# A change to a kernel

A Trainium2 kernel in Tile for eight cores. Each change is traced through the code before it is run; then its result is given, and at the end why.

## The inputs

The reference program's inputs, by name, type and shape, before any split over the cores:

~~~text
L0_attn_a_x: bfloat16 [2, 2048, 256]
L0_attn_a_w_qkv: bfloat16 [256, 768]
L0_attn_a_w_out: bfloat16 [256, 256]
L0_attn_a_pos_bias: bfloat16 [44, 16]
L0_attn_a_scale_embed: bfloat16 [44, 16]
L0_attn_a_if_gain: bfloat16 [16]
L0_attn_b_Wqkv: bfloat16 [256, 768]
L0_attn_b_Wo: bfloat16 [256, 256]
L0_ffn_W1: bfloat16 [8, 1024, 256]
L0_ffn_b1: bfloat16 [8, 1024]
L0_ffn_W2: bfloat16 [8, 256, 1024]
L0_ffn_b2: bfloat16 [8, 256]
~~~

## The kernel

This version passes the check below. Parts that the changes do not touch are left out, as marked.

~~~python
import numpy as np
import ml_dtypes
import concourse.bass as bass
from concourse import mybir
BF = mybir.dt.bfloat16
F32 = mybir.dt.float32
AF = mybir.ActivationFunctionType
ALU = mybir.AluOpType
GROUP = [list(range(8))]
DIAG = [128, 96, 384]
EPS = 1e-5
LO, HI = 1e-26, 1e26
def input_shard_spec():
    w = ("core_a", "core_b", "hbm")
    return {
        "L0_ffn_W1": (w, None, None),
        "L0_ffn_b1": (w, None),
        "L0_ffn_W2": (w, None, None),
        "L0_ffn_b2": (w, None),
    }
def _consts():
    p = np.arange(128)
# ... lines 23 to 35 left out
BANKS = [[0, 1, 2], [3, 4, 10], [5, 6, 7], [8, 9]]
def _rope():
    inv = 1.0 / 10000.0 ** (np.arange(0, 16, 2, dtype=np.float32) / 16)
    fr = np.outer(np.arange(2048, dtype=np.float32), inv)
    emb = np.concatenate([fr, fr], -1)
    e = np.arange(128) % 16
    tab = np.stack([np.cos(emb).T[e], np.sin(emb).T[e]], 1)
    return tab.reshape(128, 2, 4, 512).transpose(2, 0, 1, 3)
def kernel(tc, ins, outs):
# ... lines 45 to 70 left out
    with tc.sbuf_pool(name="per", bufs=1) as per, tc.sbuf_pool(name="wk", bufs=2) as wk, \
            tc.psum_pool(name="psm", bufs=1) as psm, \
            tc.tile_pool(name="dr", bufs=1, space=bass.MemoryType.DRAM) as dr:
        cnt = [0]
        state = {"mm": [6, 7, 0, 1], "i": 0}
        def bank(b, shape, dt=F32):
            cnt[0] += 1
            return psm.tile(shape, dt, name=f"ps{cnt[0]}", offset=2048 * b)
        def mm(shape, dt=F32):
            l = state["mm"]
            state["i"] += 1
            return bank(l[state["i"] % len(l)], shape, dt)
        def AP(t, dims):
            return bass.AP(tensor=t.tensor, offset=t.offset, ap=[list(t.ap[0])] + dims)
        xb = per.tile([128, 7, 256], BF, name="xb")
# ... lines 86 to 91 left out
        flg = per.tile([128, 2], F32, name="flg")
        nc.sync.dma_start(out=flg[:], in_=flag_dram[bass.ds(pid, 1), :, :].rearrange("o p c -> (o p) c"))
        cb = per.tile([128, n], BF, name="cb")
        nc.scalar.dma_start(out=cb[:], in_=cb_dram[:, :])
        wa = per.tile([128, 2, 768], BF, name="wa")
        nc.scalar.dma_start(out=wa[:], in_=ins["L0_attn_a_w_qkv"].rearrange("(k p) n -> p k n", p=128))
        sem_in = per.tile([44, 16], BF, name="sem_in")
        nc.scalar.dma_start(out=sem_in[:], in_=ins["L0_attn_a_scale_embed"][:, :])
        warm = per.tile([1, 1], F32, name="warm")
        nc.vector.memset(warm[:], 0.0)
        nc.scalar.activation(warm[:], warm[:], AF.Exp)
        pbx = per.tile([11, 4, 32], BF, name="pbx")
        nc.vector.memset(pbx[:], 0.0)
        pb_d = ins["L0_attn_a_pos_bias"]
        for par in range(2):
            nc.sync.dma_start(out=pbx[5 * par:5 * par + 5, :, 0:16], in_=pb_d[0:40, :].rearrange("(g j u) h -> u g j h", g=5, u=2)[par])
        nc.sync.dma_start(out=pbx[10:11, :, 0:16], in_=pb_d[40:44, :].rearrange("(o j) h -> o j h", o=1))
        ind = per.tile([11, 4, 3], BF, name="ind")
        nc.sync.dma_start(out=ind[:], in_=ind_dram[:, :, :])
        gain = per.tile([16, 1], BF, name="gain")
        nc.sync.dma_start(out=gain[:], in_=ins["L0_attn_a_if_gain"].rearrange("(a b) -> a b", b=1))
        z = wk.tile([128, 2688], BF, name="Ph", bufs=3)
        nc.gpsimd.memset(z[:], 0.0)
        Dm = [dr.tile([128, 2688], BF, name=f"Dm{i}") for i in range(4)]
        Dh = dr.tile([40, 1280], BF, name="Dh")
        nc.sync.dma_start(out=Dh[:, :], in_=z[0:40, 0:1280])
        nc.sync.dma_start(out=Dm[0][:, :], in_=z[:])
        w12 = wk.tile([128, 2, 2048], BF, name="every")
# ... lines 120 to 123 left out
        wo_raw = per.tile([128, 2, 256], BF, name="wo_raw")
        nc.sync.dma_start(out=wo_raw[:], in_=ins["L0_attn_a_w_out"].rearrange("(k p) n -> p k n", p=128))
        b1n = per.tile([8, 128], BF, name="b1n")
        nc.sync.dma_start(out=b1n[:], in_=ins["L0_ffn_b1"].rearrange("g (k p) -> (g k) p", p=128))
        b2 = per.tile([1, 256], BF, name="b2")
        nc.sync.dma_start(out=b2[:], in_=ins["L0_ffn_b2"][:, :])
        wbq = per.tile([128, 2, 768], BF, name="wbq")
        nc.sync.dma_start(out=wbq[:], in_=ins["L0_attn_b_Wqkv"].rearrange("(k p) n -> p k n", p=128))
        tabs = per.tile([128, 2, 512], BF, name="tabs")
        nc.sync.dma_start(out=tabs[:], in_=rope_dram[bass.ds(pid & 3, 1), :, :, :].rearrange("o p s t -> (o p) s t"))
        wob = per.tile([128, 2, 256], BF, name="wob")
# ... lines 135 to 137 left out
        def C(k):
            return cb[:, offs[k][0]:offs[k][1]]
        ident = C("ident")
        nhalf = per.tile([128, 8], F32, name="nhalf")
        nc.vector.memset(nhalf[:], -0.5)
        ones1 = per.tile([1, 168], BF, name="ones1")
        nc.vector.memset(ones1[:], 1.0)
        zrow = per.tile([1, 272], BF, name="zrow")
        nc.vector.memset(zrow[:], 0.0)
        onec = per.tile([128, 1], BF, name="onec")
        nc.vector.memset(onec[:], 1.0)
        kT = per.tile([128, 2, 896], BF, name="kT")
        qe = per.tile([128, 2, 600], BF, name="qe")
        qo = per.tile([128, 2, 600], BF, name="qo")
# ... lines 152 to 154 left out
        VB = [per.tile([128, 4, 16, 17], BF, name=f"VB{c}") for c in range(4)]
        V = per.tile([128, 12, 16, 17], BF, name="V")
        nc.gpsimd.memset(V[:, :, :, 16:17], 1.0)
        for c in range(4):
            nc.gpsimd.memset(VB[c][:, :, :, 16:17], 1.0)
        pmf = per.tile([128, 2], F32, name="pmf")
        nc.gpsimd.tensor_copy(pmf[:], C("pmask"))
        okt = per.tile([128, 8, 16], BF, name="okt")
        x1 = per.tile([128, 4, 256], F32, name="x1")
        x2 = per.tile([128, 4, 256], F32, name="x2")
        M = per.tile([128, 2, 256], BF, name="M")
        bM = per.tile([1, 256], BF, name="bM")
        woa = per.tile([128, 2, 256], BF, name="woa")
        def ln_stats(xs, nb, nm):
            st = wk.tile([128, nb, 6], F32, name="st" + nm)
            mv = wk.tile([128, nb, 2], F32, name="mv" + nm)
            for b in range(nb):
                nc.vector.bn_stats(st[:, b, :], xs(b))
            for b in range(nb):
                nc.vector.bn_aggr(mv[:, b, :], st[:, b, :])
            ve = wk.tile([128, nb], F32, name="ve" + nm)
            nc.vector.tensor_scalar(ve[:], mv[:, :, 1], EPS, None, op0=ALU.add)
            return mv, ve
        def rstd(ve, nb, nm):
            rs = wk.tile([128, nb], F32, name="rs" + nm)
            nc.gpsimd.tensor_tensor(rs[:], ve[:], nhalf[:, 0:nb], op=ALU.pow)
            return rs
        def copy(act, dst, src):
            (nc.scalar.copy if act else nc.vector.tensor_copy)(dst, src)
        xT = per.tile([128, 2, 896], BF, name="xT")
        lnA = {}
        def stats_a(bl, nm):
            mv, ve = ln_stats(lambda b: xb[:, bl[b], :], len(bl), nm)
            rs = rstd(ve, len(bl), nm)
            for i, b in enumerate(bl):
                lnA[b] = (mv[:, i, 0:1], rs[:, i:i + 1])
        def norm_a(bl):
            tps = []
            for b, act in bl:
                xn = wk.tile([128, 256], BF, name="xna", bufs=4)
# ... lines 195 to 204 left out
        def qproj(ct, a, b):
            ps = mm([128, 512])
            for k in range(2):
                nc.tensor.matmul(ps[:, 0:b - a], lhsT=wa[:, k, 128 * ct:128 * ct + 128], rhs=xT[:, k, 384 + a:384 + b], start=(k == 0), stop=(k == 1))
            copy(a > 0, qe[:, ct, 40 + a:40 + b], ps[:, 0:b - a])
            return lambda: nc.scalar.copy(qo[:, ct, 39 + a:39 + b], ps[:, 0:b - a])
        def kproj(ct, a, b, parts):
            ps = mm([128, 512])
            for k in range(2):
                nc.tensor.matmul(ps[:, 0:b - a], lhsT=wa[:, k, 256 + 128 * ct:384 + 128 * ct], rhs=xT[:, k, a:b], start=(k == 0), stop=(k == 1))
            return [lambda u=u, v=v: nc.scalar.copy(kT[:, ct, u:v], ps[:, u - a:v - a]) for (u, v) in parts]
        def vproj(b):
            a, nt = (128 * b, 128) if b < 7 else ((384 - 96 + 128 * (b - 7), 128) if b < 11 else (344, 40))
            ps = mm([128, 256])
            for k in range(2):
                nc.tensor.matmul(ps[0:nt, :], lhsT=xT[:, k, a:a + nt], rhs=wa[:, k, 512:768], start=(k == 0), stop=(k == 1))
            src = ps[0:nt, :].rearrange("p (h d) -> p h d", d=16)
            if b in (0, 1, 2, 7, 11):
                f = 1 if b == 7 else 0
                nc.scalar.activation(V[0:nt, b, :, 0:16], src, AF.Copy, scale=flg[0:nt, f:f + 1])
            else:
                nc.scalar.copy(V[0:nt, b, :, 0:16], src)
        wse = per.tile([128, 2, 44, 16], BF, name="wse")
        def prep_wse():
            sprep = per.tile([44, 8, 16], BF, name="sprep")
# ... lines 230 to 232 left out
            sew = per.tile([128, 44], F32, name="sew")
            def scale():
                nc.vector.tensor_scalar(sew[:], seps[:, 0:44], 1.0, 0.25, op0=ALU.add, op1=ALU.mult)
            def rest():
                for ct in range(2):
                    nc.gpsimd.tensor_tensor(wse[:, ct], AP(C("hmask")[:, 16 * ct:16 * ct + 16], [[0, 44], [1, 16]]), AP(sew[:], [[1, 44], [0, 16]]), op=ALU.mult)
                for b in (0, 1, 2, 7, 11):
                    f = 1 if b == 7 else 0
                    nc.gpsimd.tensor_scalar(V[:, b, :, 16], V[:, b, :, 16], flg[:, f:f + 1], None, op0=ALU.mult)
            return scale, rest
        def prep_ffn():
            w2T = wk.tile([128, 8, 256], BF, name="w2T", bufs=1)
            for o8 in range(8):
                tp = mm([128, 2, 128], BF)
                for k in range(2):
                    nc.tensor.transpose(tp[:, k, :], w2[:, k, 128 * o8:128 * o8 + 128], ident)
                nc.scalar.copy(w2T[:, o8, :].rearrange("p (a b) -> p a b", a=2), tp[:])
            b1p = mm([128, 8], BF)
            nc.tensor.transpose(b1p[:], b1n[:], ident[0:8, 0:8])
            b1T = per.tile([128, 8], BF, name="b1T")
            nc.scalar.copy(b1T[:], b1p[:])
            yield
            for k in range(2):
                ps = mm([128, 256])
                for o8 in range(8):
                    nc.tensor.matmul(ps[:], lhsT=w1[:, o8, 128 * k:128 * k + 128], rhs=w2T[:, o8, :], start=(o8 == 0), stop=(o8 == 7))
                nc.scalar.copy(M[:, k, :], ps[:])
            yield
            ps = mm([1, 256])
            for o8 in range(8):
                nc.tensor.matmul(ps[:], lhsT=b1T[:, o8:o8 + 1], rhs=w2T[:, o8, :], start=(o8 == 0), stop=False)
            nc.tensor.matmul(ps[:], lhsT=ident[0:1, 0:1], rhs=b2[:], start=False, stop=True)
            nc.scalar.copy(bM[:], ps[:])
            grhs = per.tile([16, 2], BF, name="grhs")
            gf = per.tile([16, 1], F32, name="gf")
            nc.gpsimd.tensor_copy(gf[:], gain[:])
            nc.gpsimd.tensor_scalar(grhs[:], C("gmask")[0:16, :], gf[:, 0:1], None, op0=ALU.mult)
            gps = mm([128, 2])
            nc.tensor.matmul(gps[:], lhsT=C("gsel")[0:16, :], rhs=grhs[:], start=True, stop=True)
            gv = per.tile([128, 2], F32, name="gv")
            nc.scalar.copy(gv[:], gps[:])
            for k in range(2):
                nc.scalar.activation(woa[:, k, :], wo_raw[:, k, :], AF.Copy, scale=gv[:, k:k + 1])
        bMb = per.tile([128, 256], F32, name="bMb")
        def prep_bmb():
            ps = mm([128, 256])
            nc.tensor.matmul(ps[:], lhsT=ones1[:, 0:128], rhs=bM[:], start=True, stop=True)
            nc.scalar.copy(bMb[:], ps[:])
        wrot = per.tile([128, 2, 2, 16, 16], BF, name="wrot")
        def prep_wrot():
            for k in range(2):
                src = wbq[:, k, 0:512].rearrange("p (w h d) -> p w h d", d=16, w=2)
                nc.gpsimd.tensor_scalar(wrot[:, k, :, :, 0:8], src[:, :, :, 8:16], -1.0, None, op0=ALU.mult)
                nc.gpsimd.tensor_copy(wrot[:, k, :, :, 8:16], src[:, :, :, 0:8])
        Phs, prods, pts = {}, {}, {}
        Phh = per.tile([40, 80, 16], BF, name="Phh")
        def products(i, ct):
            n0 = 168 if i == 0 else 128
            s_lo = -40 if i == 0 else 128 * i
            d = n0 - 128
            prod = wk.tile([128, 44, 168], BF, name="prod", bufs=3)
            prods[i, ct] = prod
            kd = kT[:, ct, 384 + 128 * i - 128:384 + 128 * i]
            qd = qe[:, ct, 40 + 128 * i:168 + 128 * i]
            if d:
                nc.gpsimd.memset(prod[:, 41:44, 0:d], 0.0)
            nc.gpsimd.tensor_tensor(prod[:, 41:43, d:n0], AP(qd, [[0, 2], [1, 128]]), AP(kd, [[32, 2], [1, 128]]), op=ALU.mult)
            nc.gpsimd.tensor_tensor(prod[:, 43, d:n0], qd, kT[:, ct, 128 * i:128 + 128 * i], op=ALU.mult)
            for par in range(2):
                ns = 21 - par
                qs = (qe, qo)[par][:, ct, s_lo + 40:s_lo + 40 + n0]
                kk = kT[:, ct, 384 + s_lo:384 + s_lo + n0]
                pieces = [(nc.vector, 0, 8), (nc.vector, 8, ns)]
                if ct == 1 and par == 1:
                    pieces = [(nc.gpsimd, 16, 20), (nc.vector, 0, 8), (nc.vector, 8, 16)]
                for (eng, j0, j1) in pieces:
                    eng.tensor_tensor(prod[:, par + 2 * j0:par + 2 * j1 - 1:2, 0:n0],
                                      bass.AP(tensor=qs.tensor, offset=qs.offset + 2 * j0, ap=[list(qs.ap[0]), [2, j1 - j0], [1, n0]]),
                                      AP(kk, [[0, j1 - j0], [1, n0]]), op=ALU.mult)
                    if eng is nc.vector:
                        yield
        SLOTS = [[8 * g + 2 * j for j in range(4)] for g in range(5)] + [[8 * g + 2 * j + 1 for j in range(4)] for g in range(5)] + [[40, 41, 42, 43]]
        scs, pTs = {}, {}
        def scores(i, ct):
            n0 = 168 if i == 0 else 128
            if ct == 0:
                scs[i] = [bank(2 + b, [128, 3, 168]) for b in range(4)]
                pTs[i] = wk.tile([128, 11, 168], BF, name="pT", bufs=1)
                for b in range(4):
                    nc.tensor.matmul(scs[i][b][:].rearrange("p a b -> p (a b)"), lhsT=pbx[:].rearrange("g a b -> g (a b)"), rhs=AP(ind[:, b, :], [[1, 3], [0, 168]]), start=True, stop=False, skip_group_check=True)
            for b, gs in enumerate(BANKS):
                for u, g in enumerate(gs):
                    for j, sl in enumerate(SLOTS[g]):
                        nc.tensor.matmul(scs[i][b][32 * j:32 * j + 16, u, 0:n0], lhsT=wse[:, ct, sl, :], rhs=prods[i, ct][:, sl, 0:n0],
                                         start=False, stop=(ct == 1), skip_group_check=True, tile_position=(0, 32 * j))
                if ct == 1:
                    for u, g in enumerate(gs):
                        if u == 0 and g != gs[-1] and gs[1] == g + 1:
                            m = 3 if gs[-1] == g + 2 else 2
                            nc.scalar.activation(pTs[i][:, g:g + m, 0:n0], scs[i][b][:, 0:m, 0:n0], AF.Exp)
                        elif g == 10:
                            nc.scalar.activation(pTs[i][:, g, 0:n0], scs[i][b][:, u, 0:n0], AF.Exp)
        def scores_late(i):
            pTs[i] = wk.tile([128, 11, 168], BF, name="pT", bufs=1)
            for b, gs in enumerate(BANKS):
                sc = bank(5, [128, 3, 168])
                nc.tensor.matmul(sc[:].rearrange("p a b -> p (a b)"), lhsT=pbx[:].rearrange("g a b -> g (a b)"), rhs=AP(ind[:, b, :], [[1, 3], [0, 168]]), start=True, stop=False, skip_group_check=True)
                for ct in range(2):
                    for u, g in enumerate(gs):
                        for j, sl in enumerate(SLOTS[g]):
                            nc.tensor.matmul(sc[32 * j:32 * j + 16, u, 0:128], lhsT=wse[:, ct, sl, :], rhs=prods[i, ct][:, sl, 0:128],
                                             start=False, stop=(ct == 1), skip_group_check=True, tile_position=(0, 32 * j))
                m = 2 if gs[-1] == 10 else len(gs)
                nc.scalar.activation(pTs[i][:, gs[0]:gs[0] + m, 0:128], sc[:, 0:m, 0:128], AF.Exp)
                if m < len(gs):
                    nc.scalar.activation(pTs[i][:, 10, 0:128], sc[:, m, 0:128], AF.Exp)
                yield
        def to_keys(i, bks=(0, 1), act=True):
            jobs = [("m", 40 if i == 0 else 0, 128, bks)]
            if i == 0:
                jobs.append(("h", 0, 40, (6, 7)))
            todo = []
            for (nm, lo, nt, bb) in jobs:
                pts[i, nm] = pt = wk.tile([nt, 704], BF, name="pt" + nm)
                tp = [bank(b_, [128, 8, 4, 32], BF) for b_ in bb]
                for u, gs in enumerate(([0, 1, 2, 3, 4, 10], [5, 6, 7, 8, 9])):
                    for v, g in enumerate(gs):
                        nc.tensor.transpose(tp[u][0:nt, v].rearrange("p a b -> p (a b)"), pTs[i][:, g, lo:lo + nt], ident)
                copy(act, AP(pt[:], [[128, 5], [32, 4], [1, 16]]), tp[0][0:nt, 0:5, :, 0:16])
                copy(act, AP(pt[:, 640:704], [[16, 4], [1, 16]]), tp[0][0:nt, 5, :, 0:16])
                copy(act, AP(pt[:, 16:704], [[128, 5], [32, 4], [1, 16]]), tp[1][0:nt, 0:5, :, 0:16])
                hold = Phh
                if nm == "m":
                    hold = Phs[i] = wk.tile([128, 168, 16], BF, name="Ph", bufs=3)
                todo.append((Dm[i][:, :] if nm == "m" else Dh[:, :], 2688 if nm == "m" else 1280, pt, nt, hold))
            for (dram, pitch, pt, nt, hold) in todo:
                sk = bass.AP(tensor=dram.tensor, offset=dram.offset, ap=[[pitch + 16, nt], [1, 656]])
                nc.sync.dma_start(out=sk, in_=pt[0:nt, 0:656])
            for (dram, pitch, pt, nt, hold) in todo:
                nc.sync.dma_start(out=hold[:].rearrange("p t h -> p (t h)"), in_=dram)
        xg = per.tile([128, 4, 2, 128], BF, name="xg")
        def attn_out(src, wo, xres, xdst, nm, bk, act, ok=None):
            rec = wk.tile([128, 16], F32, name="rec" + nm)
            nc.vector.reciprocal(rec[:], src[:, :, 16])
            at = wk.tile([128, 16, 16], BF, name="at" + nm)
            nc.vector.tensor_tensor(at[:], src[:, :, 0:16], AP(rec[:], [[1, 16], [0, 16]]), op=ALU.mult)
            if ok is not None:
                cl = wk.tile([128, 16], F32, name="cl")
                nc.vector.tensor_scalar(cl[:], rec[:], LO, HI, op0=ALU.max, op1=ALU.min)
                nc.vector.tensor_tensor(okt[:, ok], cl[:], rec[:], op=ALU.is_equal)
            yield
            tp = bank(bk, [128, 2, 128], BF)
            for k in range(2):
                nc.tensor.transpose(tp[:, k, :], at[:, 8 * k:8 * k + 8, :].rearrange("p a b -> p (a b)"), ident)
            aT = wk.tile([128, 2, 128], BF, name="aT" + nm)
            copy(act, aT[:], tp[:])
            yield
            ps = bank(bk, [128, 256])
            for k in range(2):
                nc.tensor.matmul(ps[:], lhsT=aT[:, k, :], rhs=wo[:, k, :], start=(k == 0), stop=(k == 1))
            nc.vector.tensor_tensor(xdst, ps[:], xres, op=ALU.add)
        def ffn_blk(x, dst, nm, bk, act):
            mv, ve = ln_stats(lambda b: x, 1, nm)
            xc = wk.tile([128, 256], BF, name="xc" + nm)
            nc.vector.tensor_scalar(xc[:], x, mv[:, 0, 0:1], None, op0=ALU.subtract)
            rs = rstd(ve, 1, nm)
            x1b = wk.tile([128, 256], F32, name="xb" + nm)
            nc.gpsimd.tensor_tensor(x1b[:], x, bMb[:], op=ALU.add)
            yield
            tp = bank(bk, [128, 2, 128], BF)
            for k in range(2):
                nc.tensor.transpose(tp[:, k, :], xc[:, 128 * k:128 * k + 128], ident)
            xT_ = wk.tile([128, 2, 128], BF, name="fT" + nm)
            copy(act, xT_[:], tp[:])
            yield
            ps = bank(bk, [128, 256])
            for k in range(2):
                nc.tensor.matmul(ps[:], lhsT=xT_[:, k, :], rhs=M[:, k, :], start=(k == 0), stop=(k == 1))
            nc.vector.scalar_tensor_tensor(out=dst, in0=ps[:], scalar=rs[:, 0:1], in1=x1b[:], op0=ALU.mult, op1=ALU.add)
        QM = per.tile([128, 4, 2, 2, 128], BF, name="QM")
        KT = [per.tile([128, 4, 2, 128], BF, name=f"KT{c}") for c in range(4)]
        acc = [per.tile([128, 16, 17], F32, name=f"acc{q}") for q in range(4)]
        accd = set()
        arrived = {}
        def gather(dst, src):
            with tc.collective(replica_groups=GROUP, shared_outs=[dst[:]], sems=1) as cc:
                (recv,) = cc.sems
                cc.remote_dma_broadcast_einops(dst[:], src, remote_sem=recv, repeat="R p f -> S p R f")
                cc.wait_inc(recv, 16, acquire=[dst[:]])
        def rope_mm(c, w, bk):
            ps = bank(bk, [128, 2, 2, 128])
            for ct in range(2):
                for k in range(2):
                    o_ = 256 * w + 128 * ct
                    nc.tensor.matmul(ps[:, 0, ct, :], lhsT=wbq[:, k, o_:o_ + 128], rhs=xg[:, c, k, :], start=(k == 0), stop=(k == 1))
                for k in range(2):
                    nc.tensor.matmul(ps[:, 1, ct, :], lhsT=wrot[:, k, w, 8 * ct:8 * ct + 8, :].rearrange("p a b -> p (a b)"),
                                     rhs=xg[:, c, k, :], start=(k == 0), stop=(k == 1))
            return ps
        def rope_ew(c, ps, dst):
            m_ = wk.tile([128, 2, 2, 128], BF, name="ropem")
            for s in range(2):
                nc.vector.tensor_tensor(m_[:, s], ps[:, s], AP(tabs[:, s, 128 * c:128 * c + 128], [[0, 2], [1, 128]]), op=ALU.mult)
            nc.vector.tensor_tensor(dst, m_[:, 0], m_[:, 1], op=ALU.add)
        def chain(i):
            bk = 6 + i % 2
            Wd = wk.tile([128, 3, 16, 17], BF, name="Wd")
            for di in range(3):
                vb = {0: 2, 1: 7, 2: 0}[di] + i
                pp_ = pts[i, "m"][:, 656 + 16 * di:672 + 16 * di]
                nc.gpsimd.tensor_tensor(Wd[:, di], V[:, vb], AP(pp_, [[1, 16], [0, 17]]), op=ALU.mult)
            yield
            o = bank(bk, [128, 16, 17])
            of = o[:].rearrange("p h e -> p (h e)")
            for di in range(3):
                nc.tensor.matmul(of, lhsT=ident, rhs=Wd[:, di].rearrange("p h e -> p (h e)"), start=(di == 0), stop=False, skip_group_check=True)
            for h in range(16):
                if i == 0:
                    nc.tensor.matmul(o[0:40, h, :], lhsT=Phh[:, 40:80, h], rhs=V[0:40, 11, h, :], start=False, stop=False, skip_group_check=True)
                else:
                    nc.tensor.matmul(o[0:40, h, :], lhsT=Phs[i - 1][:, 128:168, h], rhs=V[:, 2 + i, h, :], start=False, stop=False, skip_group_check=True)
            for h in range(16):
                nc.tensor.matmul(o[:, h, :], lhsT=Phs[i][:, 0:128, h], rhs=V[:, 3 + i, h, :], start=False, stop=(h == 15), skip_group_check=True)
            yield
            yield from post(i, o, i)
        def post(i, o, ok=None):
            bk = 6 + i % 2
            act = i == 0
            yield from attn_out(o, woa, xb[:, 3 + i, :], x1[:, i, :], "A", bk, act, ok)
            yield from ffn_blk(x1[:, i, :], x2[:, i, :], "f", bk, act)
            mv, ve = ln_stats(lambda b: x2[:, i, :], 1, "g")
            rs = rstd(ve, 1, "g")
            yield
            xn = wk.tile([128, 256], BF, name="xng")
            nc.vector.tensor_scalar(xn[:], x2[:, i, :], mv[:, 0, 0:1], rs[:, 0:1], op0=ALU.subtract, op1=ALU.mult)
            yield
            tp = bank(bk, [128, 2, 128], BF)
            for k in range(2):
                nc.tensor.transpose(tp[:, k, :], xn[:, 128 * k:128 * k + 128], ident)
            copy(act, xg[:, i], tp[:])
            yield
            kv = wk.tile([128, 512], BF, name="kv")
            every = wk.tile([128, 8, 512], BF, name="every")
            ps = rope_mm(i, 1, bk)
            psv = bank(0 if i == 0 else 5, [128, 256])
            for k in range(2):
                nc.tensor.matmul(psv[:], lhsT=xg[:, i, k, :], rhs=wbq[:, k, 512:768], start=(k == 0), stop=(k == 1))
            rope_ew(i, ps, kv[:, 0:256].rearrange("p (a b) -> p a b", a=2))
            copy(act, kv[:, 256:512], psv[:])
            arrived[i] = every
            gather(every, kv[:])
            yield
            ps = rope_mm(i, 0, 1 if i == 0 else bk)
            qr = wk.tile([128, 2, 128], BF, name="qr")
            rope_ew(i, ps, qr[:])
            for par in range(2):
                nc.vector.tensor_scalar(QM[:, i, :, par, :], qr[:], pmf[:, par:par + 1], None, op0=ALU.mult)
        base = nc.s_assert_within(pidv & 4, 0, 4, skip_runtime_bounds_check_because="only bit 2 is kept")
        def unpack(c):
            nc.vector.tensor_copy(KT[c][:].rearrange("p s a t -> p s (a t)"), arrived[c][:, bass.ds(base, 4), 0:256])
            nc.vector.tensor_copy(VB[c][:, :, :, 0:16], arrived[c][:, bass.ds(base, 4), 256:512].rearrange("p s (h d) -> p s h d", d=16))
        stn = [0]
        def bpass(q, ks):
            O = None
            tiles = [(c, ct, gp, sp) for c in ks for ct in range(2) for gp in range(2) for sp in range(2)]
            pend = []
            def flush(c, ct, gp, sp, pt, last):
                nonlocal O
                if O is None:
                    O = bank(4, [128, 16, 17])
                    nc.tensor.matmul(O[:].rearrange("p h e -> p (h e)"), lhsT=ones1[:, 0:128], rhs=zrow[:], start=True, stop=False, skip_group_check=True)
                for u in range(2):
                    for s in range(2):
                        for par in range(2):
                            h = 8 * ct + 2 * (2 * gp + u) + par
                            nc.tensor.matmul(O[:, h, :], lhsT=pt[:, u, s, par, :], rhs=VB[c][:, 2 * sp + s, h, :],
                                             start=False, stop=(last and u + s + par == 3), skip_group_check=True)
            for (c, ct, gp, sp) in tiles:
                st = bank(2 * (stn[0] % 2), [128, 2, 2, 2, 128])
                stn[0] += 1
                for s in range(2):
                    for u in range(2):
                        p0 = 32 * (2 * gp + u)
                        nc.tensor.matmul(st[:, u, s], lhsT=KT[c][p0:p0 + 32, 2 * sp + s, ct, :],
                                         rhs=QM[p0:p0 + 32, q, ct], start=True, stop=True)
                pt = wk.tile([128, 2, 2, 2, 128], BF, name="pb", bufs=4)
                nc.scalar.activation(pt[:], st[:], AF.Exp, scale=0.25)
                pend.append((c, ct, gp, sp, pt))
                if len(pend) > 2:
                    flush(*pend.pop(0), False)
                yield
            while pend:
                flush(*pend.pop(0), len(pend) == 0)
            if q in accd:
                nc.vector.tensor_tensor(acc[q][:], O[:], acc[q][:], op=ALU.add)
            else:
                nc.vector.tensor_copy(acc[q][:], O[:])
                accd.add(q)
            yield
        def tail(q, fast=True):
            bk = 6 + q % 2
            act = q == 3
            x3 = wk.tile([128, 256], F32, name="x3")
            yield from attn_out(acc[q], wob, x2[:, q, :], x3[:], "B", bk, act, 4 + q if fast else None)
            w = 258 if fast and q == 3 else 256
            fin = wk.tile([128, 258], BF, name="fin")
            if w > 256:
                nc.gpsimd.memset(fin[:, 256:258], 0.0)
                nc.vector.tensor_reduce(fin[:, 256:257], okt[:].rearrange("p a b -> p (a b)"), mybir.AxisListType.X, ALU.min)
            yield from ffn_blk(x3[:], fin[:, 0:256], "t", bk, act)
            ev = wk.tile([128, 8, w], BF, name="every")
            gather(ev, fin[:, 0:w])
            yield
            if w > 256:
                arrived["ok"] = ev
            nc.sync.dma_start(out=out_d[:, :].rearrange("(r i p) c -> i p r c", r=8, p=128)[q], in_=ev[:, :, 0:256])
        def shifted_a(i, Vd, pbrow, neg):
            sc = bank(0, [128, 2, 512])
            for b in range(2):
                nc.tensor.matmul(sc[:, b, 0:352], lhsT=ones1[:, 0:128], rhs=pbrow[:, 352 * b:352 * b + 352], start=True, stop=False, skip_group_check=True)
            for ct in range(2):
                for sl, dl in enumerate(deltas):
                    pr = wk.tile([128, 256], BF, name="xng")
# ... lines 556 to 559 left out
            ss = wk.tile([128, 44, 16], F32, name="prod", bufs=3)
# ... lines 561 to 563 left out
            mx = wk.tile([128, 16], F32, name="recA")
# ... lines 565 to 567 left out
            o = wk.tile([128, 16, 17], F32, name="every")
            for sl, dl in enumerate(deltas):
                vs = wk.tile([128, 16, 17], BF, name="pb", bufs=4)
                r0 = 384 + 128 * i - dl
                nc.sync.dma_start(out=vs[:].rearrange("p h e -> p (h e)"), in_=Vd[r0:r0 + 128, :])
                pv = o if sl == 0 else wk.tile([128, 16, 17], F32, name="Wd")
# ... lines 574 to 577 left out
        def shifted_b(q):
            O = bank(4, [128, 16, 17])
            nc.tensor.matmul(O[:].rearrange("p h e -> p (h e)"), lhsT=ones1[:, 0:128], rhs=zrow[:], start=True, stop=False, skip_group_check=True)
            for h in range(16):
                ct, p0, par = h // 8, 32 * ((h % 8) // 2), h % 2
                S = bank(0, [128, 4, 512])
                for c in range(4):
                    nc.tensor.matmul(S[:, c].rearrange("p (s t) -> p s t", s=4), lhsT=QM[p0:p0 + 32, q, ct, par, :], rhs=KT[c][p0:p0 + 32, :, ct, :], start=True, stop=True)
                mx = wk.tile([128, 1], F32, name="mxB")
                nc.vector.tensor_reduce(mx[:], S[:].rearrange("p c t -> p (c t)"), mybir.AxisListType.X, ALU.max)
                nc.vector.tensor_scalar(mx[:], mx[:], -0.25, None, op0=ALU.mult)
                pq = wk.tile([128, 2048], BF, name="Ph", bufs=3)
                nc.scalar.activation(pq[:], S[:].rearrange("p c t -> p (c t)"), AF.Exp, bias=mx[:, 0:1], scale=0.25)
                pk = wk.tile([128, 16, 128], BF, name="Ph", bufs=3)
# ... lines 592 to 599 left out
        def shifted():
            Vd = dr.tile([896, 272], BF, name="Vd")
            nc.sync.dma_start(out=Vd[:, :].rearrange("(n p) c -> p n c", p=128), in_=V[:, 0:7].rearrange("p n h e -> p n (h e)"))
            neg = wk.tile([128, 4, 44], F32, name="Ph", bufs=3)
            nc.sync.dma_start(out=neg[:], in_=neg_dram[:, :, :])
            nf = wk.tile([128, 1], F32, name="mxB")
            nc.vector.tensor_scalar(nf[:], flg[:, 0:1], -1.0, 1.0, op0=ALU.mult, op1=ALU.add)
            nc.vector.tensor_scalar(neg[:], neg[:], nf[:, 0:1], None, op0=ALU.mult)
            pbrow = wk.tile([1, 704], BF, name="pT", bufs=1)
# ... lines 609 to 612 left out
            for q in range(4):
                shifted_b(q)
                run(tail(q, False))
        def run(g, k=1000):
            for _ in range(k):
                if next(g, "end") == "end":
                    return False
            return True
        with tc.manual_schedule(engines={mybir.EngineType.PE, mybir.EngineType.Activation, mybir.EngineType.DVE,
# ... lines 622 to 633 left out
            for ct in range(2):
                kc = kproj(ct, 0, 512, [(256, 512), (0, 256)])
                kc[0]()
                qproj(ct, 0, 256)()
                kqs.append(kc[1])
            for f in kqs:
                f()
            run(products(0, 0))
            for b in (11, 3, 2, 7, 0):
                vproj(b)
            for ct in range(2):
                kproj(ct, 512, 896, [(512, 896)])[0]()
                qproj(ct, 256, 512)()
            state["mm"] = [6, 7, 0, 1]
            run(products(0, 1))
            prep_wrot()
            scores(0, 0)
            pf = prep_ffn()
            run(pf, 1)
            ch = [chain(i) for i in range(4)]
            run(products(1, 0))
            state["mm"] = [6, 7]
            scores(0, 1)
            to_keys(0)
            run(products(1, 1))
            run(ch[0], 1)
            run(pf, 1)
            scores(1, 0)
            scores(1, 1)
            to_keys(1)
            run(products(2, 0))
            run(products(2, 1))
            run(pf)
            prep_bmb()
            for b in (4, 8, 1, 5, 9):
                vproj(b)
            run(ch[1], 1)
            def keep_warm(k):
                wps_ = bank(5, [128, 512])
                for _ in range(k):
                    nc.tensor.matmul(wps_[:], lhsT=ident, rhs=wa[:, 0, 0:512], start=True, stop=True)
            run(ch[0], 1)
            for _ in range(5):
                run(ch[0], 1)
                keep_warm(2)
            run(ch[1], 1)
            run(ch[0], 1)
            run(ch[1], 1)
            run(ch[0], 1)
            run(ch[1], 1)
            run(ch[0])
            keep_warm(2)
            scores(2, 0)
            run(ch[1], 1)
            scores(2, 1)
            run(ch[1], 1)
            to_keys(2)
            run(ch[1], 1)
            for b in (6, 10):
                vproj(b)
            unpack(0)
            def late():
                yield from products(3, 0)
                yield from products(3, 1)
                yield from scores_late(3)
                to_keys(3, (5, 5), False)
                yield
            bg = [ch[1], late(), ch[2], ch[3]]
            def pump(n):
                for _ in range(n):
                    for g in bg[:2]:
                        if not run(g, 1):
                            bg.remove(g)
            def pas(q, ks):
                for _ in bpass(q, ks):
                    pump(1)
            pas(0, [0])
            run(ch[1])
            unpack(1)
            pas(0, [1])
            pas(1, [0, 1])
            run(ch[2])
            unpack(2)
            pas(0, [2])
            pas(1, [2])
            pas(2, [0, 1, 2])
            run(ch[3])
            unpack(3)
            pas(0, [3])
            bg.append(tail(0))
            pas(1, [3])
            bg.append(tail(1))
            pas(2, [3])
            bg.append(tail(2))
            pas(3, [0, 1, 2, 3])
            while bg:
                pump(1)
            run(tail(3))
            ps = bank(7, [1, 8])
            nc.tensor.matmul(ps[:], lhsT=onec[:], rhs=arrived["ok"][:, :, 256], start=True, stop=True)
            bad = per.tile([1, 1], mybir.dt.int32, name="bad")
            sm = per.tile([1, 1], F32, name="sm")
            nc.vector.tensor_reduce(sm[:], ps[:], mybir.AxisListType.X, ALU.add)
            nc.vector.tensor_scalar(bad[:], sm[:], 1023.5, None, op0=ALU.is_lt)
        rb = nc.values_load(bad[0:1, 0:1], min_val=0, max_val=1, skip_runtime_bounds_check_because="the result of a comparison")
        with tc.If(rb > 0):
            shifted()
~~~

## The check

Each version is built for the chip and then run in the instruction-level simulator with its race detector on. The run must end, and the outputs must be finite and agree with the reference within bounds. A version can fail by a data race, a semaphore race, a deadlock, NaN or inf, wrong values, a read of memory that it has not written, or a refusal by the build. The simulator fills memory that was never written with NaN and refuses most reads of bytes that still belong to an earlier tile. Tile gives a tile its slot at its first write; tiles of one tag take their slots in the order in which the code first writes them, while other ready work may be reordered; a deadlock over slots is found when the kernel is built.

## Change 1, to the kernel above

~~~diff
--- before.py
+++ after.py
@@ -159,6 +159,7 @@
             nc.gpsimd.memset(VB[c][:, :, :, 16:17], 1.0)
         pmf = per.tile([128, 2], F32, name="pmf")
         nc.gpsimd.tensor_copy(pmf[:], C("pmask"))
+        recs = per.tile([128, 8, 16], F32, name="recs")
         okt = per.tile([128, 8, 16], BF, name="okt")
         x1 = per.tile([128, 4, 256], F32, name="x1")
         x2 = per.tile([128, 4, 256], F32, name="x2")
@@ -257,16 +258,12 @@
                 for o8 in range(8):
                     nc.tensor.matmul(ps[:], lhsT=w1[:, o8, 128 * k:128 * k + 128], rhs=w2T[:, o8, :], start=(o8 == 0), stop=(o8 == 7))
                 nc.scalar.copy(M[:, k, :], ps[:])
-            yield
             ps = mm([1, 256])
             for o8 in range(8):
                 nc.tensor.matmul(ps[:], lhsT=b1T[:, o8:o8 + 1], rhs=w2T[:, o8, :], start=(o8 == 0), stop=False)
             nc.tensor.matmul(ps[:], lhsT=ident[0:1, 0:1], rhs=b2[:], start=False, stop=True)
             nc.scalar.copy(bM[:], ps[:])
-            grhs = per.tile([16, 2], BF, name="grhs")
-            gf = per.tile([16, 1], F32, name="gf")
-            nc.gpsimd.tensor_copy(gf[:], gain[:])
-            nc.gpsimd.tensor_scalar(grhs[:], C("gmask")[0:16, :], gf[:, 0:1], None, op0=ALU.mult)
+            yield
             gps = mm([128, 2])
             nc.tensor.matmul(gps[:], lhsT=C("gsel")[0:16, :], rhs=grhs[:], start=True, stop=True)
             gv = per.tile([128, 2], F32, name="gv")
@@ -279,6 +276,11 @@
             nc.tensor.matmul(ps[:], lhsT=ones1[:, 0:128], rhs=bM[:], start=True, stop=True)
             nc.scalar.copy(bMb[:], ps[:])
         wrot = per.tile([128, 2, 2, 16, 16], BF, name="wrot")
+        grhs = per.tile([16, 2], BF, name="grhs")
+        def prep_gain():
+            gf = per.tile([16, 1], F32, name="gf")
+            nc.gpsimd.tensor_copy(gf[:], gain[:])
+            nc.gpsimd.tensor_scalar(grhs[:], C("gmask")[0:16, :], gf[:, 0:1], None, op0=ALU.mult)
         def prep_wrot():
             for k in range(2):
                 src = wbq[:, k, 0:512].rearrange("p (w h d) -> p w h d", d=16, w=2)
@@ -286,7 +288,7 @@
                 nc.gpsimd.tensor_copy(wrot[:, k, :, :, 8:16], src[:, :, :, 0:8])
         Phs, prods, pts = {}, {}, {}
         Phh = per.tile([40, 80, 16], BF, name="Phh")
-        def products(i, ct):
+        def products(i, ct, fine=False):
             n0 = 168 if i == 0 else 128
             s_lo = -40 if i == 0 else 128 * i
             d = n0 - 128
@@ -305,6 +307,8 @@
                 pieces = [(nc.vector, 0, 8), (nc.vector, 8, ns)]
                 if ct == 1 and par == 1:
                     pieces = [(nc.gpsimd, 16, 20), (nc.vector, 0, 8), (nc.vector, 8, 16)]
+                if fine:
+                    pieces = [(e, j, min(j + 4, b_)) for (e, a_, b_) in pieces for j in range(a_, b_, 4)]
                 for (eng, j0, j1) in pieces:
                     eng.tensor_tensor(prod[:, par + 2 * j0:par + 2 * j1 - 1:2, 0:n0],
                                       bass.AP(tensor=qs.tensor, offset=qs.offset + 2 * j0, ap=[list(qs.ap[0]), [2, j1 - j0], [1, n0]]),
@@ -342,6 +346,8 @@
                         for j, sl in enumerate(SLOTS[g]):
                             nc.tensor.matmul(sc[32 * j:32 * j + 16, u, 0:128], lhsT=wse[:, ct, sl, :], rhs=prods[i, ct][:, sl, 0:128],
                                              start=False, stop=(ct == 1), skip_group_check=True, tile_position=(0, 32 * j))
+                    if ct == 0:
+                        yield
                 m = 2 if gs[-1] == 10 else len(gs)
                 nc.scalar.activation(pTs[i][:, gs[0]:gs[0] + m, 0:128], sc[:, 0:m, 0:128], AF.Exp)
                 if m < len(gs):
@@ -372,14 +378,10 @@
                 nc.sync.dma_start(out=hold[:].rearrange("p t h -> p (t h)"), in_=dram)
         xg = per.tile([128, 4, 2, 128], BF, name="xg")
         def attn_out(src, wo, xres, xdst, nm, bk, act, ok=None):
-            rec = wk.tile([128, 16], F32, name="rec" + nm)
-            nc.vector.reciprocal(rec[:], src[:, :, 16])
+            rec = recs[:, ok] if ok is not None else wk.tile([128, 16], F32, name="rec" + nm)[:]
+            nc.vector.reciprocal(rec, src[:, :, 16])
             at = wk.tile([128, 16, 16], BF, name="at" + nm)
-            nc.vector.tensor_tensor(at[:], src[:, :, 0:16], AP(rec[:], [[1, 16], [0, 16]]), op=ALU.mult)
-            if ok is not None:
-                cl = wk.tile([128, 16], F32, name="cl")
-                nc.vector.tensor_scalar(cl[:], rec[:], LO, HI, op0=ALU.max, op1=ALU.min)
-                nc.vector.tensor_tensor(okt[:, ok], cl[:], rec[:], op=ALU.is_equal)
+            nc.vector.tensor_tensor(at[:], src[:, :, 0:16], AP(rec, [[1, 16], [0, 16]]), op=ALU.mult)
             yield
             tp = bank(bk, [128, 2, 128], BF)
             for k in range(2):
@@ -451,13 +453,16 @@
                     nc.tensor.matmul(o[0:40, h, :], lhsT=Phh[:, 40:80, h], rhs=V[0:40, 11, h, :], start=False, stop=False, skip_group_check=True)
                 else:
                     nc.tensor.matmul(o[0:40, h, :], lhsT=Phs[i - 1][:, 128:168, h], rhs=V[:, 2 + i, h, :], start=False, stop=False, skip_group_check=True)
+            yield
             for h in range(16):
                 nc.tensor.matmul(o[:, h, :], lhsT=Phs[i][:, 0:128, h], rhs=V[:, 3 + i, h, :], start=False, stop=(h == 15), skip_group_check=True)
+                if h == 7 and i >= 2:
+                    yield
             yield
             yield from post(i, o, i)
         def post(i, o, ok=None):
             bk = 6 + i % 2
-            act = i == 0
+            act = i <= 1
             yield from attn_out(o, woa, xb[:, 3 + i, :], x1[:, i, :], "A", bk, act, ok)
             yield from ffn_blk(x1[:, i, :], x2[:, i, :], "f", bk, act)
             mv, ve = ln_stats(lambda b: x2[:, i, :], 1, "g")
@@ -473,12 +478,18 @@
             yield
             kv = wk.tile([128, 512], BF, name="kv")
             every = wk.tile([128, 8, 512], BF, name="every")
-            ps = rope_mm(i, 1, bk)
-            psv = bank(0 if i == 0 else 5, [128, 256])
+            psv = bank((0, 4, bk, bk)[i], [128, 256])
+            if i < 2:
+                ps = rope_mm(i, 1, bk)
             for k in range(2):
                 nc.tensor.matmul(psv[:], lhsT=xg[:, i, k, :], rhs=wbq[:, k, 512:768], start=(k == 0), stop=(k == 1))
+            if i >= 2:
+                copy(act, kv[:, 256:512], psv[:])
+                yield
+                ps = rope_mm(i, 1, bk)
             rope_ew(i, ps, kv[:, 0:256].rearrange("p (a b) -> p a b", a=2))
-            copy(act, kv[:, 256:512], psv[:])
+            if i < 2:
+                copy(act, kv[:, 256:512], psv[:])
             arrived[i] = every
             gather(every, kv[:])
             yield
@@ -486,58 +497,70 @@
             qr = wk.tile([128, 2, 128], BF, name="qr")
             rope_ew(i, ps, qr[:])
             for par in range(2):
-                nc.vector.tensor_scalar(QM[:, i, :, par, :], qr[:], pmf[:, par:par + 1], None, op0=ALU.mult)
+                (nc.gpsimd if i == 0 else nc.vector).tensor_scalar(QM[:, i, :, par, :], qr[:], pmf[:, par:par + 1], None, op0=ALU.mult)
         base = nc.s_assert_within(pidv & 4, 0, 4, skip_runtime_bounds_check_because="only bit 2 is kept")
         def unpack(c):
             nc.vector.tensor_copy(KT[c][:].rearrange("p s a t -> p s (a t)"), arrived[c][:, bass.ds(base, 4), 0:256])
             nc.vector.tensor_copy(VB[c][:, :, :, 0:16], arrived[c][:, bass.ds(base, 4), 256:512].rearrange("p s (h d) -> p s h d", d=16))
-        stn = [0]
-        def bpass(q, ks):
-            O = None
-            tiles = [(c, ct, gp, sp) for c in ks for ct in range(2) for gp in range(2) for sp in range(2)]
+        tile_no = [0]
+        bg = []
+        def stream(passes):
+            tiles = []
+            for n_, (q, ks, last) in enumerate(passes):
+                tl = [(c, ct, gp, sp) for c in ks for ct in range(2) for gp in range(2) for sp in range(2)]
+                ps_ = {"q": q, "bank": 4 + n_ % 2, "last": last}
+                tiles += [(ps_, t, j == 0, j == len(tl) - 1) for j, t in enumerate(tl)]
             pend = []
-            def flush(c, ct, gp, sp, pt, last):
-                nonlocal O
-                if O is None:
-                    O = bank(4, [128, 16, 17])
-                    nc.tensor.matmul(O[:].rearrange("p h e -> p (h e)"), lhsT=ones1[:, 0:128], rhs=zrow[:], start=True, stop=False, skip_group_check=True)
+            def flush(ps_, t, first, last, pt):
+                c, ct, gp, sp = t
+                q = ps_["q"]
+                if first:
+                    ps_["O"] = bank(ps_["bank"], [128, 16, 17])
+                    nc.tensor.matmul(ps_["O"][:].rearrange("p h e -> p (h e)"), lhsT=ones1[:, 0:128], rhs=zrow[:], start=True, stop=False, skip_group_check=True)
+                O = ps_["O"]
                 for u in range(2):
                     for s in range(2):
                         for par in range(2):
                             h = 8 * ct + 2 * (2 * gp + u) + par
                             nc.tensor.matmul(O[:, h, :], lhsT=pt[:, u, s, par, :], rhs=VB[c][:, 2 * sp + s, h, :],
                                              start=False, stop=(last and u + s + par == 3), skip_group_check=True)
-            for (c, ct, gp, sp) in tiles:
-                st = bank(2 * (stn[0] % 2), [128, 2, 2, 2, 128])
-                stn[0] += 1
+                if last:
+                    if q in accd:
+                        nc.vector.tensor_tensor(acc[q][:], O[:], acc[q][:], op=ALU.add)
+                    elif not ps_["last"]:
+                        nc.vector.tensor_copy(acc[q][:], O[:])
+                        accd.add(q)
+                    if ps_["last"]:
+                        bg.append(tail(q, src=acc[q] if q in accd else O))
+            for (ps_, t, first, last) in tiles:
+                c, ct, gp, sp = t
+                st = bank(2 * (tile_no[0] % 2), [128, 2, 2, 2, 128])
+                tile_no[0] += 1
                 for s in range(2):
                     for u in range(2):
                         p0 = 32 * (2 * gp + u)
                         nc.tensor.matmul(st[:, u, s], lhsT=KT[c][p0:p0 + 32, 2 * sp + s, ct, :],
-                                         rhs=QM[p0:p0 + 32, q, ct], start=True, stop=True)
+                                         rhs=QM[p0:p0 + 32, ps_["q"], ct], start=True, stop=True)
                 pt = wk.tile([128, 2, 2, 2, 128], BF, name="pb", bufs=4)
                 nc.scalar.activation(pt[:], st[:], AF.Exp, scale=0.25)
-                pend.append((c, ct, gp, sp, pt))
+                pend.append((ps_, t, first, last, pt))
                 if len(pend) > 2:
-                    flush(*pend.pop(0), False)
+                    flush(*pend.pop(0))
                 yield
             while pend:
-                flush(*pend.pop(0), len(pend) == 0)
-            if q in accd:
-                nc.vector.tensor_tensor(acc[q][:], O[:], acc[q][:], op=ALU.add)
-            else:
-                nc.vector.tensor_copy(acc[q][:], O[:])
-                accd.add(q)
-            yield
-        def tail(q, fast=True):
+                flush(*pend.pop(0))
+        def tail(q, fast=True, src=None):
             bk = 6 + q % 2
             act = q == 3
             x3 = wk.tile([128, 256], F32, name="x3")
-            yield from attn_out(acc[q], wob, x2[:, q, :], x3[:], "B", bk, act, 4 + q if fast else None)
+            yield from attn_out(src or acc[q], wob, x2[:, q, :], x3[:], "B", bk, act, 4 + q if fast else None)
             w = 258 if fast and q == 3 else 256
             fin = wk.tile([128, 258], BF, name="fin")
             if w > 256:
                 nc.gpsimd.memset(fin[:, 256:258], 0.0)
+                cl = wk.tile([128, 8, 16], F32, name="cl", bufs=1)
+                nc.vector.tensor_scalar(cl[:], recs[:], LO, HI, op0=ALU.max, op1=ALU.min)
+                nc.vector.tensor_tensor(okt[:], cl[:], recs[:], op=ALU.is_equal)
                 nc.vector.tensor_reduce(fin[:, 256:257], okt[:].rearrange("p a b -> p (a b)"), mybir.AxisListType.X, ALU.min)
             yield from ffn_blk(x3[:], fin[:, 0:256], "t", bk, act)
             ev = wk.tile([128, 8, w], BF, name="every")
@@ -647,6 +670,9 @@
             state["mm"] = [6, 7, 0, 1]
             run(products(0, 1))
             prep_wrot()
+            prep_gain()
+            junk = wk.tile([128, 1], BF, name="junk", bufs=1)
+            nc.vector.tensor_copy(junk[:], cb[:, bass.ds(base, 1)])
             scores(0, 0)
             pf = prep_ffn()
             run(pf, 1)
@@ -657,78 +683,75 @@
             to_keys(0)
             run(products(1, 1))
             run(ch[0], 1)
-            run(pf, 1)
+            for b in (4, 8, 1):
+                vproj(b)
+            run(pf)
+            prep_bmb()
             scores(1, 0)
             scores(1, 1)
             to_keys(1)
             run(products(2, 0))
             run(products(2, 1))
-            run(pf)
-            prep_bmb()
-            for b in (4, 8, 1, 5, 9):
+            run(ch[1], 1)
+            run(products(3, 0))
+            run(ch[0], 3)
+            scores(2, 0)
+            run(ch[0], 1)
+            scores(2, 1)
+            run(ch[0], 1)
+            run(ch[1], 1)
+            run(ch[0], 1)
+            to_keys(2)
+            run(ch[0], 1)
+            run(ch[1], 1)
+            run(ch[0], 1)
+            run(ch[1], 1)
+            run(ch[0], 1)
+            run(ch[1], 1)
+            run(ch[0], 1)
+            run(ch[1], 1)
+            run(ch[0])
+            run(ch[1], 1)
+            state["mm"] = [1, 3]
+            for b in (5, 9):
                 vproj(b)
             run(ch[1], 1)
-            def keep_warm(k):
-                wps_ = bank(5, [128, 512])
-                for _ in range(k):
-                    nc.tensor.matmul(wps_[:], lhsT=ident, rhs=wa[:, 0, 0:512], start=True, stop=True)
-            run(ch[0], 1)
-            for _ in range(5):
-                run(ch[0], 1)
-                keep_warm(2)
-            run(ch[1], 1)
-            run(ch[0], 1)
-            run(ch[1], 1)
-            run(ch[0], 1)
-            run(ch[1], 1)
-            run(ch[0])
-            keep_warm(2)
-            scores(2, 0)
-            run(ch[1], 1)
-            scores(2, 1)
-            run(ch[1], 1)
-            to_keys(2)
+            run(ch[2], 1)
+            run(ch[1], 1)
             run(ch[1], 1)
             for b in (6, 10):
                 vproj(b)
+            run(ch[1])
+            run(ch[2], 3)
             unpack(0)
-            def late():
-                yield from products(3, 0)
+            def wait_tile(n_):
+                while tile_no[0] < n_:
+                    yield
+            def side():
                 yield from products(3, 1)
+                unpack(1)
+                yield
                 yield from scores_late(3)
                 to_keys(3, (5, 5), False)
+            def main():
+                yield from ch[2]
                 yield
-            bg = [ch[1], late(), ch[2], ch[3]]
-            def pump(n):
-                for _ in range(n):
-                    for g in bg[:2]:
-                        if not run(g, 1):
-                            bg.remove(g)
-            def pas(q, ks):
-                for _ in bpass(q, ks):
-                    pump(1)
-            pas(0, [0])
-            run(ch[1])
-            unpack(1)
-            pas(0, [1])
-            pas(1, [0, 1])
-            run(ch[2])
-            unpack(2)
-            pas(0, [2])
-            pas(1, [2])
-            pas(2, [0, 1, 2])
-            run(ch[3])
-            unpack(3)
-            pas(0, [3])
-            bg.append(tail(0))
-            pas(1, [3])
-            bg.append(tail(1))
-            pas(2, [3])
-            bg.append(tail(2))
-            pas(3, [0, 1, 2, 3])
+                yield from wait_tile(tile_no[0] + 5)
+                unpack(2)
+                yield from wait_tile(24)
+                yield from ch[3]
+                yield from wait_tile(tile_no[0] + 6)
+                unpack(3)
+            bg += [side(), main()]
+            def pump():
+                for g in bg[:2]:
+                    if not run(g, 1):
+                        bg.remove(g)
+            for _ in stream([(0, [0, 1], False), (1, [0, 1, 2], False), (0, [2, 3], True), (1, [3], True),
+                             (2, [0, 1, 2, 3], True), (3, [0, 1, 2, 3], True)]):
+                pump()
             while bg:
-                pump(1)
-            run(tail(3))
+                pump()
             ps = bank(7, [1, 8])
             nc.tensor.matmul(ps[:], lhsT=onec[:], rhs=arrived["ok"][:, :, 256], start=True, stop=True)
             bad = per.tile([1, 1], mybir.dt.int32, name="bad")
~~~

### Trace

1. Hunks in order.
 - `recs` [128,8,16] F32 is added to `per`.
 - `prep_ffn` moves one yield; `grhs`/`gf` move to `prep_gain`.
 - `products` gains `fine`, default False.
 - `scores_late` yields between `ct` 0 and 1 (bank 5).
 - `attn_out` writes `recs[:, ok]`; the clamp test leaves it.
 - `chain` gains yields with `o` open in bank 6 or 7.
 - `post`: `act` for i<=1; `psv` in banks 0, 4, bk, bk; a yield for i>=2; `QM[0]` on gpsimd.
 - `bpass` becomes `stream` (st banks 0-1/2-3, O banks 4/5); `tail` takes `src` and does the clamp with tag `cl`, bufs=1.
 - The main schedule is reordered; `junk` is added; `keep_warm` goes.

2. `grhs` and `gf`. The tile `grhs` is made before `prep_gain`, and `prep_gain()` precedes `pf = prep_ffn()`. It writes `grhs` from `gf`, itself copied from `gain`. The reader `rhs=grhs[:]` runs in `run(pf)`, later. `bM` is written in that same run, before `prep_bmb()`. M, woa and bMb all precede step 2 of `ch[0]`. Names and order hold.

3. `junk` copies `cb[:, bass.ds(base, 1)]`. `base` lies in 0..4 and is defined above the scheduled part; `cb` is a loaded tile whose DMA Tile orders. The copy is bf16 SBUF to SBUF on VectorE, and nobody reads `junk`. Nothing there can be unwritten.

4. The `prod` tag, bufs=3. Order: (0,0) s0, (0,1) s1, (1,0) s2, (1,1) s0, (2,0) s1, (2,1) s2, (3,0) s0, (3,1) s1. Does `run(products(3, 0))` ahead of `scores(2, 0)` wait on itself? Slot s0 was last read in `scores(1, 1)`, earlier; (3,1) reuses s1, read in `scores(2, 0)`, ahead of the stream. No slot cycle.

5. Tags `ptm`, `Ph`, `Wd`. `to_keys(2)` reuses the slot of `pts[0]`, whose last reader is step 1 of `ch[0]`, already run; `to_keys(3)` reuses that of `pts[1]`, read in step 1 of `ch[1]`. `Ph`: z s0, Phs[0] s1, Phs[1] s2, Phs[2] s0, Phs[3] s1; Phs[0]'s readers are chains 0 and 1, both finished before the stream. `Wd` of chain 2 reuses chain 0's, consumed in its step 2. All readers precede.

6. V blocks. Chain 1 step 1 reads 3, 8, 1 and later 4: `for b in (4, 8, 1)` comes before. Chain 2 step 1 reads 4, 9, 2: `for b in (5, 9)` comes before; its step 3 reads 5. Chain 3 reads 5, 10, 3 and 6: `for b in (6, 10)` comes before. Each block has its writer first.

7. PSUM before the stream. With `state["mm"] = [6, 7]`, `vproj`, `run(pf)` and `prep_bmb` end before `ch[0]` opens bank 6. `ch[1]` opens bank 7 in its step 2 and holds it over yields; what runs between is `ch[0]` on bank 6 and `to_keys(2)` on banks 0 and 1. Does `psv` of chain 0 in bank 0 meet `to_keys(2)`? It comes at step 11, `to_keys(2)` after step 7, with its copies issued. Chain 1's `psv` in bank 4 follows the last exp of `scores(2, 1)`. The late `vproj` calls use banks 1 and 3, idle between `run(ch[0])` and the stream. `ch[2]` opens bank 6 only after `ch[0]` has finished.

8. Stream tile numbers: passes cover 0-15, 16-39, 40-55, 56-63, 64-95, 96-127, with O in banks 4,5,4,5,4,5. The flush lags two tiles. Bank 5 is also used by `scores_late` and `to_keys(3, (5, 5), False)`: can pass 1 open bank 5 first? `side`: four yields from `products(3, 1)` (pumps 1-4), `unpack(1)` at pump 5, eight yields in `scores_late` (pumps 6-13), `to_keys` at pump 14. Pass 1's zeroing matmul comes in the flush after tile 18 is appended, following pump 18. So bank 5 is handed over in order. In the mid-group yields, PE writes banks 0-4 and 6, so bank 5's written bits are not cleared; the Trainium skill's PSUM page confines `first_mm` clearing to its own bank.

9. `main`. `ch[2]` enters at yield 4 of 13; pumps 1-9 give yields 5-13, pump 10 ends it. Pump 11 sets the target 16; pump 16 runs `unpack(2)`; tile 32 is the first with c=2. Pump 24 starts `ch[3]` (`pts[3]` made at pump 14); its 13 yields take pumps 24-36, pump 37 finishes it and sets target 43; pump 43 runs `unpack(3)`; tile 48 is the first with c=3. `unpack(1)` at pump 5 precedes tile 8. KT, VB and QM are written before each read.

10. For i>=2, `psv` and `rope_mm` share bk: `copy(act, kv[:, 256:512], psv[:])` is issued before `ps = rope_mm(i, 1, bk)`, and the read of K's `ps` comes before the q `ps`. Is `kv` whole at the gather? Both halves are written by then.

11. `every`, bufs 2: w12 s0, every0 s1, every1 s0, every2 s1, every3 s0. every2 is first written at pump 9, after `unpack(0)`; every3 at pump 36, after `unpack(1)`. The tail tiles follow `unpack(2)` and `unpack(3)`. Gather 1 now precedes `unpack(0)`, but the slots differ and each call has its own `sems=1`. Each core sends before its unpack waits, so no cross-core cycle appears.

12. Passes and tails. Pass 0 fills acc[0], pass 1 acc[1]; passes 2 and 3 add into them and append tails 0 and 1. Passes 4 and 5 never fill acc: `src=acc[q] if q in accd else O` hands over O in bank 4 or 5. Is O still intact when read? After pass 4 bank 4 is not reopened on the fast path, nor is bank 5 after pass 5. The reciprocal and multiply each take one PSUM input, as VectorE allows. `src or acc[q]` relies on a tile being truthy, which an ordinary object is.

13. `pb`, bufs=4: at most three tiles are pending before a flush. Fits.

14. `recs`. Rows 0-3 come from `post(i, o, i)`, 4-7 from tails. `cl` reads all of `recs` in tail 3 after its own `attn_out`; tail 2 was appended after tile 97 and starts about thirty pumps earlier, so its row is written. `AP(rec, ...)` uses the slice's own offset. Tails 0/2 use bank 6, 1/3 bank 7, and tails sharing a bank follow one another.

15. `QM[0]` on gpsimd: `qr`, `pmf`, `QM` are SBUF, so the PSUM ban does not apply; Tile orders Pool against the PE read.

16. The fallback calls `tail(q, False)` with `src` None and reads acc[q]; the lines of `shifted_b` that would write acc are left out. The space total cannot be formed; growth is about 1 KiB.

17. Weighing: no fault was followed to an end. The riskiest access is bank 5 shared by `scores_late(3)`, `to_keys(3, (5, 5), False)` and pass 1; the count of pump 14 against the flush after tile 18 closes it. The remaining doubt is the unseen builder and fallback lines. The forecast is a pass.

Verdict before the run: it passes the check (chance of passing: 82 in 100).

### Result

The version passed the check.

## Why change 1 passed

A near version read memory that it had not written, or went out of bounds:

~~~text
concourse.bass_interp.WorkerFailure: Worker process crashed during simulation: 1 (exit code 1), 2 (exit code 1), 3 (exit code 1), 4 (exit code 1), 5 (exit code 1), 6 (exit code 1), 7 (exit code 1), 8 (exit code 1)
Worker 1 raised RuntimeError: Attempt to read data for sbuf tensor KT3_205 (id: 54) accessed memory that's uninitialized
(The other workers' errors are in this exception's `raised`, and on stderr.)
~~~

From that version to this one:

~~~diff
--- before.py
+++ after.py
@@ -748,5 +748,5 @@
                     if not run(g, 1):
                         bg.remove(g)
-            for _ in stream([(0, [0, 1], False), (1, [0, 1], False), (0, [2, 3], True), (1, [2, 3], True),
+            for _ in stream([(0, [0, 1], False), (1, [0, 1, 2], False), (0, [2, 3], True), (1, [3], True),
                              (2, [0, 1, 2, 3], True), (3, [0, 1, 2, 3], True)]):
                 pump()
~~~

The place that the near version breaks is `unpack(3)`, the only writer of `KT[3]`, against the first stream tile with c=3. Both are placed by trace order, and `stream` itself holds no wait for an unpack.

Each `pump()` follows one tile. `ch[2]` enters with 4 of its 13 yields used, pumps 1-9 use the rest, and pump 10 ends it. `wait_tile(tile_no[0] + 5)` lasts until pump 16 (`unpack(2)`), and `wait_tile(24)` until pump 24. `ch[3]` takes pumps 24-36 and ends at pump 37. `wait_tile(tile_no[0] + 6)` then puts `unpack(3)` at pump 43.

With `(1, [0, 1, 2], False), (0, [2, 3], True)` the passes cover tiles 0-15, 16-39 and 40-55. The first c=3 tile is 48, written after pump 48, so five pumps remain.

The near version had `(1, [0, 1], False)`, so `(0, [2, 3], True)` covered tiles 32-47 and c=3 began at tile 40. That tile's matmul was traced before pump 41, ahead of `unpack(3)`, and the message names `KT3_205` as uninitialized.

The deciding rule comes from the code and the message: a read written ahead of the only write has no earlier write to depend on. c=2 starts at tile 32 in both versions.

On a chip. No chip run of this version is shown, and a pass in the simulator leaves that open.

The trace in hindsight. Step 9 decided it: "pump 43 runs `unpack(3)`; tile 48 is the first with c=3". Recounting gives the same 13 yields, pumps 16, 24, 37 and 43, and tiles 32 and 48. The weighing called bank 5 the riskiest access; step 8's pump 14 against the flush after tile 18 also recounts correctly, but the near version shows that the order of `unpack(3)` is what its list of passes breaks. Its margin is not the smallest: `unpack(1)` at pump 5 leaves three pumps before tile 8.

The pass settles the open doubt about the builder for this version. Step 16 rested on left-out lines of `shifted_b`; the arithmetic of that fallback is not run so far as the result shows.

To carry over. When background generators advanced once per tile write what the tile stream reads, count the pump of each write against the first tile that reads it. Recount whenever the list of passes changes.
